# A change to a kernel

A Trainium2 kernel in raw Bass. Each change is traced through the code before it is run; then its result is given, and at the end why.

## The inputs

From the reference program:

~~~python
kernel_name = 'mk_xattn_seq_d4_seqx_r8_eb9bf3'
~~~

The reference program's inputs, by name, type and shape:

~~~text
x: float32 [8, 100, 256]
ctx_1024: float32 [8, 1444, 128]
pos_1xS: int32 [1, 100]
mask_BxS2_bk0: bool [8, 1444]
mask_BxS_ik0: int32 [8, 100]
L0_xattn_ln_q_g: float32 [256]
L0_xattn_ln_q_b: float32 [256]
L0_xattn_Wq: float32 [256, 1024]
L0_xattn_Wkv: float32 [128, 2048]
L0_xattn_Wo: float32 [1024, 256]
L0_xattn_attn_gate: float32 [1]
L0_xattn_ln_ff_g: float32 [256]
L0_xattn_ln_ff_b: float32 [256]
L0_xattn_W1: float32 [256, 1024]
L0_xattn_W2: float32 [1024, 256]
L0_xattn_ff_gate: float32 [1]
L1_xattn_ln_in_w: float32 [256]
L1_xattn_ln_post_attn_w: float32 [256]
L1_xattn_ln_post_cross_w: float32 [256]
L1_xattn_v_qkv: float32 [256, 768]
L1_xattn_l_qkv: float32 [256, 768]
L1_xattn_v_dense: float32 [256, 256]
L1_xattn_l_dense: float32 [256, 256]
L1_xattn_cq_w: float32 [256, 128]
L1_xattn_ckv_w: float32 [128, 256]
L1_xattn_cdense_w: float32 [128, 256]
L1_xattn_v_gate: float32 [256, 688]
L1_xattn_v_up: float32 [256, 688]
L1_xattn_v_down: float32 [688, 256]
L1_xattn_l_gate: float32 [256, 688]
L1_xattn_l_up: float32 [256, 688]
L1_xattn_l_down: float32 [688, 256]
L2_xattn_W_mem: float32 [256, 128]
L2_xattn_W_gate: float32 [256, 512]
L2_xattn_b_gate: float32 [256]
L2_xattn_norm_w: float32 [256]
L3_xattn_W_mem: float32 [256, 128]
L3_xattn_W_gate: float32 [256, 512]
L3_xattn_b_gate: float32 [256]
L3_xattn_norm_w: float32 [256]
~~~

## The kernel

This version passes the check below. Parts that the changes do not touch are left out, as marked.

~~~python
import numpy as np
import concourse.bass as bass
from concourse import mybir
from contextlib import ExitStack
FP32 = mybir.dt.float32
FP32R = mybir.dt.float32r
U8 = mybir.dt.uint8
I32 = mybir.dt.int32
ALU = mybir.AluOpType
ACT = mybir.ActivationFunctionType
AX = mybir.AxisListType
P = 128
B, S, D = 8, 100, 256
T = B * S
HALF = T // 2
C = D // P
# ... lines 17 to 20 left out
HD1, CHD1 = 16, 8
# ... lines 22 to 45 left out
LEAD = 1024
# ... lines 47 to 61 left out
def build_layers(nc, ins, out):
    ctx = ExitStack()
    with ctx:
# ... lines 65 to 71 left out
        work = sb("work", [P, 9160])
# ... lines 73 to 88 left out
        vm = sb("vm", [P, T])
# ... lines 90 to 96 left out
        ps = ctx.enter_context(nc.psum_tensor("ps", [P, 8, 512], FP32))
        mask_u8 = late[:, :].bitcast(U8)
        rot = late[:, 0:P]
        causal = late[0:S, P:P + S]
        rstat = late[0:S, P + S:P + S + 6 * HEADS].rearrange("p (j n) -> p j n", j=2)
        raw = work[:, 0:1536]
        outT = work[:, 1536:3136]
        bias = work[:, 3136:6024].rearrange("p (j k) -> p j k", j=2)
        rbc = work[:, 6024:7048].rearrange("p (j k) -> p j k", j=2)
        diag = work[:, 7048:7560].rearrange("p (j k) -> p j k", j=4)
        qb = work[:, 7560:9160].rearrange("p (j k) -> p j k", j=2)
        raw_narrow = wide[:, 5:7, :].rearrange("p u k -> p (u k)")[:, 0:1536]
        xe = work[:, 1536:4736].rearrange("p (e c t) -> p e c t", e=2, c=C)
# ... lines 110 to 115 stand in the diff
        wo = wflat[:, 0:2048].rearrange("p (c n) -> p c n", c=8)
        w1 = wflat[:, 2048:4096].rearrange("p (c n) -> p c n", c=C)
        w2 = wflat[:, 4096:6144].rearrange("p (c n) -> p c n", c=8)
        wqkv = wflat[:, 6144:9216].rearrange("p (e c n) -> p e c n", e=2, c=C)
        wcq = wflat[:, 9216:9472].rearrange("p (c n) -> p c n", c=C)
        wdn1 = wflat[:, 0:1024].rearrange("p (e c n) -> p e c n", e=2, c=C)
        kbd = wflat[:, 1024:4224].rearrange("p (j h q) -> p j h q", j=2, h=HEADS)
        sself = wflat[0:S, 4224:7424].rearrange("p (j h q) -> p j h q", j=2, h=HEADS)
        wgu = wflat[:, 0:5504].rearrange("p (g e c n) -> p g e c n", g=2, e=2, c=C)
# ... lines 125 to 137 left out
        qk = big[:, 0:4 * T].rearrange("p (c t) -> p c t", c=4)
# ... lines 139 to 144 left out
        hexp = big[:, 0:12 * HALF].rearrange("p (e c t) -> p e c t", e=2, c=FC1)
        mc = big[:, 0:2 * T].rearrange("p (c t) -> p c t", c=C)
        gate = big[:, 2 * T:4 * T].rearrange("p (c t) -> p c t", c=C)
        ctxT = xn
        rotated = work[:, 4736:5536].rearrange("p (j t) -> p j t", j=2)
# ... lines 150 to 156 left out
        VEC = {n: k for k, n in enumerate(
            ["ln_q_g", "ln_q_b", "ln_ff_g", "ln_ff_b", "ln_in", "ln_cross", "ln_post", "n2", "n3", "b2", "b3"])}
        def raw_ctx(l):
            return raw if len(ATTS[l]["groups"]) > 1 else raw_narrow
        def vcol(name, c):
            return vec[:, 2 * VEC[name] + c:2 * VEC[name] + c + 1]
# ... lines 163 to 172 left out
        load_rot = sem("load_rot")
# ... lines 174 to 184 left out
        norm_ok = sem("norm_ok")
        gates_ok = sem("gates_ok")
        DENSE = ["q0", "o0", "f1", "f2", "qk", "rt", "vt", "d1", "cq", "cd", "gu", "dn", "g2", "g3"]
        mm = {n: sem(f"{n}_mm") for n in DENSE}
        ev = {n: sem(f"{n}_ev") for n in DENSE}
        rt_s = sem("rt_s")
        xe_v = sem("xe_v")
        xe_l = sem("xe_l")
# ... lines 193 to 202 left out
        rope = sem("rope")
        sa_kbd = sem("sa_kbd")
        sa_s = sem("sa_s")
        sa_m = sem("sa_m")
# ... lines 207 to 215 left out
        sa_out = sem("sa_out")
        wcv_ok = sem("wcv_ok")
        stored = sem("stored")
        base = [{n: LEAD + B * sum(COUNTS[m][n] for m in range(l)) for n in A} for l in range(5)]
# ... lines 220 to 224 left out
        def wait(eng, l, name, i, j, k=0):
# ... lines 226 to 232 left out
        def plan(a, k, nxt, after_next=False):
# ... lines 234 to 244 left out
            return [(m * a["item_slots"] // n, it) for m, it in enumerate(items)]
# ... lines 246 to 261 left out
        def _(sp):
            for n in STARTED_BY["sync"]:
                sp.sem_inc(A[n], LEAD)
            sp.dma_start(x[:, :, :], ins["xT"]).then_inc(load_x, 16)
            for dst, src in [(vec[:, :], ins["vec"]), (ident[:, :], ins["ident"]),
# ... lines 267 to 270 left out
                sp.dma_start(dst, src).then_inc(load_consts, 16)
# ... lines 272 to 274 left out
            def attention_loads(l, ready):
                narrow = len(ATTS[l]["groups"]) == 1
                def load_ctxT(i, j):
                    wait(sp, l, "t_lo" if narrow else "n_lo", i, j - 1, 1)
                    carry_wait(sp, "loads")
                    sp.dma_start(raw[:, 0:SK], ins["ctxT"][bass.ds(sp.snap(i * 2 + j), 1), :, :]
                                 .rearrange("o p k -> p (o k)")).then_inc(A["raw_t"], 16)
                def load_queries(i, j):
                    b = sp.snap(i * 2 + j)
                    ready()
# ... lines 285 to 337 left out
            attention_loads(0, lambda: sp.wait_ge(ev["q0"], 16))
# ... lines 339 to 346 left out
            sp.dma_start(rot, ins["rot"]).then_inc(load_rot, 16)
            sp.dma_start(causal, ins["causal"]).then_inc(load_rot, 16)
# ... lines 349 to 354 left out
            attention_loads(1, lambda: sp.wait_ge(ev["cq"], 2))
# ... lines 356 to 361 left out
                sp.dma_start(wdown[:, e, 0:FC1 - 1, :], ins["down"][e, 0:(FC1 - 1) * P, :]
                             .rearrange("(c p) n -> p c n", p=P)).then_inc(load_down, 16)
                sp.dma_start(wdown[0:FF1 % P, e, FC1 - 1, :], ins["down"][e, (FC1 - 1) * P:FF1, :])\
                  .then_inc(load_down, 16)
            for l in (2, 3):
                if l == 2:
                    sp.wait_ge(mm["cd"], 4)
                else:
                    sp.wait_ge(mm["g2"], 4)
# ... lines 371 to 378 stand in the diff
        def _(pe):
            for n in STARTED_BY["tensor"]:
                pe.sem_inc(A[n], LEAD)
            pe.sem_inc(sa_ctt, LEAD)
            pe.sem_inc(sa_s, LEAD)
            pe.sem_inc(sa_c, LEAD)
            def bank(t, m):
                return ps[:, 4 * t + m % 4, 0:HALF]
            def half(ap, t):
                return ap[:, t * HALF:(t + 1) * HALF]
            def norm(n, centre):
                if centre:
                    for t in range(2):
                        if n == 0:
                            pe.wait_ge(load_x, 16)
                            pe.wait_ge(consts, 1)
                        else:
                            pe.wait_ge(ev["o0"], 2 * t + 2)
                        for c in range(C):
                            last = pe.matmul(bank(t, 0), ones[:, :], half(x[:, c, :], t), start=c == 0, stop=c == C - 1)
                        last.then_inc(mean_mm, 1)
                for t in range(2):
                    pe.wait_ge(squared, 2 * n + t + 1)
                    for c in range(C):
                        last = pe.matmul(bank(t, 1), ones[:, :], half(xn[:, c, :], t), start=c == 0, stop=c == C - 1)
                    last.then_inc(var_mm, 1)
            def dense(name, tiles, operands, ready):
                for t in range(2):
                    ready(t)
                    for m in range(tiles):
                        if m >= 4:
                            pe.wait_ge(ev[name], t * tiles + m - 3)
                        ops = operands(t, m)
                        rows = ops[0][0].shape[1]
                        for n, (w, v) in enumerate(ops):
                            last = pe.matmul(bank(t, m)[0:rows, :], w, v, start=n == 0, stop=n == len(ops) - 1)
                        last.then_inc(mm[name], 1)
            def attention(l):
# ... lines 417 to 420 left out
                def q_piece(i, j, xq):
# ... lines 422 to 431 left out
                    dst = ps[:, xq % 3, :]
                    if l == 0:
                        h0, h1 = a["q_pieces"][xq]
                        for n in range(h0, h1):
                            h = head_at(n)
                            r = DH0 * (h % 2)
                            last = pe.matmul(dst[:, (n - h0) * S:(n - h0 + 1) * S], wk0[r:r + DH0, h // 2, :],
                                             qb[r:r + DH0, p, (h // 2) * S:(h // 2 + 1) * S], start=True, stop=True)
                    elif l == 1:
                        last = pe.matmul(dst[:, 0:c1 - c0], wck, qbd1[:, c0:c1], start=True, stop=True)
                    else:
                        for c in range(C):
                            last = pe.matmul(dst[:, 0:S], wmem[:, c, :], qb[:, p, c * S:(c + 1) * S],
                                             start=c == 0, stop=c == C - 1)
                    last.then_inc(A["q_mm"], 1)
                def s_piece(i, j, g, u, jj):
# ... lines 448 to 463 left out
                    dst = ps[0:m, jj, 0:k1 - k0]
                    for r, (w, v) in enumerate([(qhi, thi), (qhi, tlo), (qlo, thi)]):
                        last = pe.matmul(dst, w[:, p, col:col + m], v[:, p, k0:k1], start=r == 0, stop=r == 2)
                    last.then_inc(A["s_mm"], 1)
                def t_tile(i, j, k, c):
# ... lines 469 to 472 left out
                    dst = ps[:, 3 + tt % ring, :]
                    off = 0
                    for ch in tiles[c]:
                        kr, ks = chunk_rows(ch), chunk_start(ch)
                        for u, rows in enumerate(groups[k]):
                            src = wide[0:rows, slot_of(a, k, u, j), ks:ks + kr]
                            last = pe.transpose(dst[0:kr, off:off + rows], src, ident[0:rows, 0:rows])
                            off += rows
                    last.then_inc(A["t_mm"], 1)
                def pv_tile(i, j, k, c):
# ... lines 483 to 489 left out
                    for n, ch in enumerate(tiles[c]):
                        kr = chunk_rows(ch)
                        for r, (lh, rh) in enumerate([(nhi, pthi), (nhi, ptlo), (nlo, pthi)]):
# ... lines 493 to 496 left out
                def rb(i, j, k):
# ... lines 498 to 503 left out
                    for u, rows in enumerate(groups[k]):
# ... lines 505 to 534 left out
                def step(i, j, k, nxt, before=None, after_next=False):
                    last = k == ngr - 1
                    items = plan(a, k, nxt, after_next)
                    for s in range(nt + 2):
# ... lines 539 to 545 left out
                        if before is not None and s - a["c_slot"] in range(a["c_pieces"]):
# ... lines 547 to 580 left out
            norm(0, True)
            def ready(t):
                pe.wait_ge(norm_ok, 2 * t + 2)
                if t == 0:
                    pe.wait_ge(load_w0, 48)
                    pe.wait_ge(cossin_ok, 1)
            dense("q0", 8, lambda t, m: [(wq[:, c, m * P:(m + 1) * P], half(xn[:, c, :], t)) for c in range(C)], ready)
            pe.wait_ge(ev["q0"], 16)
            attention(0)
            def ready(t):
                pe.wait_ge(A["c_ev"], done(0, "c_ev"))
                pe.wait_ge(load_wo, 16)
            dense("o0", 2, lambda t, m: [(wo[:, c, m * P:(m + 1) * P], half(big8[:, c, :], t)) for c in range(8)], ready)
            norm(1, True)
            def ready(t):
                pe.wait_ge(norm_ok, 4 + 2 * t + 2)
                pe.wait_ge(load_w12, 32)
            dense("f1", 8, lambda t, m: [(w1[:, c, m * P:(m + 1) * P], half(xn[:, c, :], t)) for c in range(C)], ready)
            def ready(t):
                pe.wait_ge(ev["f1"], 8 * t + 8)
            dense("f2", 2, lambda t, m: [(w2[:, c, m * P:(m + 1) * P], half(big8[:, c, :], t)) for c in range(8)], ready)
            norm(2, False)
            def experts(w, t, m, n=P):
                return [(w[:, e, c, m * P:m * P + n], half(xe[:, e, c, :], t)) for e in range(2) for c in range(C)]
            def ready(t):
# ... lines 606 to 623 stand in the diff
                    pe.wait_ge(sa_m, i * 8 + (LEAD + 4 * (j - 1) + n + 1))
                    last = pe.matmul(ps[0:S, n, 0:4 * S], qsb[:, j % 2, n // 2, :], kbd[:, j % 2, 4 * n:4 * n + 4, :],
                                     start=True, stop=True)
                    last.then_inc(sa_s, 1)
            def sa_transposes(i, j):
                pe.wait_ge(sa_e, i * 2 + (LEAD + j + 1))
                for n in range(4):
                    pe.wait_ge(sa_pt, i * 8 + (LEAD + 4 * j + n - 1))
                    for h in range(4):
# ... lines 633 to 635 left out
            def sa_values(i, j):
                pe.wait_ge(sa_pt, i * 8 + (LEAD + 4 * j + 4))
                pe.wait_ge(sa_ct, i * 2 + (LEAD + j))
                for h in range(HEADS):
                    last = pe.matmul(ps[0:S, 6, h * HD1:(h + 1) * HD1], ptself[:, h, :],
                                     vtok[:, bass.ds(i * 2 + j, 1), h * HD1:(h + 1) * HD1].rearrange("p o d -> p (o d)"),
                                     start=True, stop=True)
                last.then_inc(sa_c, 1)
            def sa_turn(i, j):
                pe.wait_ge(sa_ct, i * 2 + (LEAD + j + 1))
                pe.wait_ge(sa_out, i * 2 + (LEAD + j))
                for c in range(C):
                    last = pe.transpose(ps[:, 7, c * S:(c + 1) * S], ctok[:, c * P:(c + 1) * P], ident[0:S, 0:S])
                last.then_inc(sa_ctt, 1)
            sa_scores(0, 0)
            sa_scores(0, 1)
            sa_transposes(0, 0)
            sa_values(0, 0)
            with pe.Fori(0, B // 2 - 1) as i:
                for j in (1, 2):
                    sa_scores(i, j + 1)
                    sa_transposes(i, j)
                    sa_turn(i, j - 1)
                    sa_values(i, j)
            sa_transposes(B // 2 - 1, 1)
            sa_turn(B // 2 - 1, 0)
            sa_values(B // 2 - 1, 1)
            sa_turn(B // 2 - 1, 1)
            def ready(t):
                pe.wait_ge(xe_l, 2 + t + 1)
                pe.wait_ge(load_d1, 32)
# ... lines 667 to 673 stand in the diff
            pe.wait_ge(load_w1att, 32)
            attention(1)
            def ready(t):
                pe.wait_ge(A["c_ev"], done(1, "c_ev"))
                pe.wait_ge(load_cd, 16)
            dense("cd", 2, lambda t, m: [(wcd[:, m * P:(m + 1) * P], half(cT, t))], ready)
            norm(4, False)
            for t in range(2):
                if t == 0:
                    pe.wait_ge(load_gu, 64)
                pe.wait_ge(xe_l, 4 + t + 1)
                for m in range(FC1):
# ... lines 686 to 688 left out
                    for g in range(2):
                        for n in range(4):
                            e, c = n // 2, n % 2
                            last = pe.matmul(ps[0:rows, 4 * t + (2 * m + g) % 4, 0:HALF],
                                             wgu[:, g, e, c, m * P:m * P + rows], half(xe[:, e, c, :], t),
# ... lines 694 to 697 left out
                pe.wait_ge(ev["gu"], t * FC1 + FC1)
                for m in range(C):
                    for n in range(2 * FC1):
                        e, c = n // FC1, n % FC1
                        rows = min(P, FF1 - c * P)
                        last = pe.matmul(bank(t, m), wdown[0:rows, e, c, m * P:(m + 1) * P], hexp[0:rows, e, c, :],
                                         start=n == 0, stop=n == 2 * FC1 - 1)
                    last.then_inc(mm["dn"], 1)
            for l in (2, 3):
                name = f"g{l}"
                pe.wait_ge(load_w23, 48 * (l - 1))
# ... lines 709 to 715 stand in the diff
                dense(name, 2, lambda t, m: [(wgate[:, n, m * P:(m + 1) * P], half((x if n < 2 else mc)[:, n % 2, :], t))
                                             for n in range(4)], ready)
                norm(l + 3, False)
        @block.scalar
        def _(act):
            for n in STARTED_BY["scalar"]:
                act.sem_inc(A[n], LEAD)
            act.sem_inc(sa_e, LEAD)
            act.sem_inc(sa_pt, LEAD)
            act.sem_inc(sa_out, LEAD)
            def bank(t, m):
                return ps[:, 4 * t + m % 4, 0:HALF]
            def tok(ap, t):
                return ap[:, :, t * HALF:(t + 1) * HALF]
            def norm(n, centre, eps):
                for t in range(2):
                    if centre:
                        act.wait_ge(centred, 2 * n + t + 1)
                        src = xc
                    else:
                        x_ready(n, t)
                        src = x
                    act.activation(tok(xn, t), tok(src, t), ACT.Square).then_inc(squared, 1)
                for t in range(2):
                    act.wait_ge(var_mm, 2 * n + t + 1)
                    act.activation(rstd[:, t * HALF:(t + 1) * HALF], bank(t, 1), ACT.Sqrt, bias=eps[:, 0:1],
                                   scale=1.0 / D)\
                       .then_inc(std_ok, 1)
            def x_ready(n, t):
                if n == 2:
                    act.wait_ge(ev["f2"], 2 * t + 2)
                elif n == 3:
                    act.wait_ge(ev["d1"], 2 * t + 2)
                elif n == 4:
                    act.wait_ge(ev["cd"], 2 * t + 2)
                else:
                    act.wait_ge(fuse, 4 * (n - 5) + 2 * t + 2)
            def attention(l):
# ... lines 754 to 756 left out
                scale = 1.0 if l < 2 else D ** -0.5
                def q_hi(i, j, xq):
                    wait(act, l, "q_mm", i, j, xq + 1)
                    c0, c1 = q_cols(a, xq)
                    act.activation(qhi[:, j % 2, c0:c1], ps[:, xq % 3, 0:c1 - c0], ACT.Copy, scale=scale)\
                       .then_inc(A["q_hi"], 1)
                def p_exp(i, j, g, u):
# ... lines 764 to 766 left out
                    act.activation(wide[0:m, s, :], wide[0:m, s, :], ACT.Exp, bias=negmax[0:m, s:s + 1], scale=-1.0,
                                   accum_out=den[0:m, s:s + 1]).then_inc(A["p_exp"], 1)
                def pt_hi(i, j, k, c):
# ... lines 770 to 774 left out
                    act.activation(pthi[0:kr, tt % ring, 0:w], ps[0:kr, 3 + tt % ring, 0:w], ACT.Copy)\
                       .then_inc(A["pt_hi"], 1)
                def rb_out(i, j, k):
# ... lines 778 to 781 left out
                    act.activation(rbc[:, g_par, 0:w], ps[:, 7, 0:w], ACT.Copy).then_inc(A["rb_sb"], 1)
                def c_out(i, j, xq):
                    b = i * 2 + j
                    wait(act, l, "c_mm", i, j, xq + 1)
                    if l == 0:
                        dst, w = big8[:, 4 * xq:4 * xq + 4, bass.ds(b * S, S)], 4
                    elif l == 1:
                        dst, w = cT[:, bass.ds(b * S, S)].unsqueeze(1), 1
                    else:
                        dst, w = mc[:, :, bass.ds(b * S, S)], 2
                    act.activation(dst, ps[:, 7, 0:w * S].rearrange("p (c t) -> p c t", c=w), ACT.Copy)\
                       .then_inc(A["c_ev"], 1)
                def step(i, j, k, nxt, before=None, after_next=False):
# ... lines 795 to 797 left out
                    for s in range(nt + 2):
# ... lines 799 to 806 left out
                        if before is not None and s - a["c_slot"] in range(a["c_pieces"]):
# ... lines 808 to 839 left out
            norm(0, True, eps5)
            act.wait_ge(consts, 2)
            for t in range(2):
                for m in range(8):
                    act.wait_ge(mm["q0"], 8 * t + m + 1)
                    act.activation(big8[:, m, t * HALF:(t + 1) * HALF], bank(t, m), ACT.Copy, scale=DH0 ** -0.5)\
                       .then_inc(ev["q0"], 1)
            attention(0)
            norm(1, True, eps5)
            for t in range(2):
                for m in range(8):
                    act.wait_ge(mm["f1"], 8 * t + m + 1)
                    act.activation(big8[:, m, t * HALF:(t + 1) * HALF], bank(t, m), ACT.Gelu).then_inc(ev["f1"], 1)
            norm(2, False, eps6)
# ... lines 854 to 860 stand in the diff
            def sa_exp(i, j):
                act.wait_ge(sa_sub, i * 2 + (LEAD + j + 1))
                act.activation(sself[:, j % 2, :, :], sself[:, j % 2, :, :], ACT.Exp).then_inc(sa_e, 1)
            def sa_copies(i, j):
                for n in range(4):
                    act.wait_ge(sa_t, i * 8 + (4 * j + n + 1))
                    if n == 0:
                        act.wait_ge(sa_c, i * 2 + (LEAD + j))
                    act.activation(ptself[:, 4 * n:4 * n + 4, :], ps[0:S, 4 + n % 2, 0:4 * S]
                                   .rearrange("p (h q) -> p h q", h=4), ACT.Copy).then_inc(sa_pt, 1)
            def sa_result(i, j):
                act.wait_ge(sa_ctt, i * 2 + (LEAD + j + 1))
                act.activation(ctxT[:, :, bass.ds((i * 2 + j) * S, S)],
                               ps[:, 7, 0:2 * S].rearrange("p (c t) -> p c t", c=C), ACT.Copy).then_inc(sa_out, 1)
# ... lines 875 to 885 left out
            norm(3, False, eps6)
            for t in range(2):
                act.wait_ge(mm["cq"], t + 1)
                act.activation(cq[:, t * HALF:(t + 1) * HALF], bank(t, 0), ACT.Copy, scale=float(np.float32(CHD1 ** -0.5)))\
                   .then_inc(ev["cq"], 1)
            attention(1)
            norm(4, False, eps6)
            for t in range(2):
                for m in range(FC1):
# ... lines 895 to 898 left out
                    act.activation(gsilu[0:rows, m % 2, :], ps[0:rows, 4 * t + (2 * m) % 4, 0:HALF], ACT.Silu)\
                       .then_inc(gu_silu, 1)
            for l in (2, 3):
                attention(l)
                name = f"g{l}"
                for t in range(2):
                    for m in range(C):
                        act.wait_ge(mm[name], 2 * t + m + 1)
                        act.activation(gate[:, m, t * HALF:(t + 1) * HALF], bank(t, m), ACT.Sigmoid,
                                       bias=vcol(f"b{l}", m)).then_inc(ev[name], 1)
                norm(l + 3, False, eps6)
        @block.vector
        def _(dve):
            for n in STARTED_BY["vector"]:
                dve.sem_inc(A[n], LEAD)
            for s_ in (sa_m, sa_x, sa_sub, sa_den, sa_ct):
                dve.sem_inc(s_, LEAD)
            steps = [0]
            def chain(ins):
                steps[0] += 1
                ins.then_inc(norm_step, 1)
                dve.wait_ge(norm_step, steps[0])
            def bank(t, m):
                return ps[:, 4 * t + m % 4, 0:HALF]
            def tok(ap, t):
# ... lines 924 to 930 stand in the diff
                        dve.scalar_tensor_tensor(tok(xc, t), both(bank(t, 0)), -1.0 / D, tok(x, t), ALU.mult, ALU.add)\
                           .then_inc(centred, 1)
                src = xc if centre else x
                for t in range(2):
# ... lines 935 to 947 stand in the diff
                        dve.wait_ge(mm[name], 2 * t + m + 1)
                        xs = x[:, m, t * HALF:(t + 1) * HALF]
                        if gcol is None:
                            dve.tensor_tensor(xs, bank(t, m), xs, ALU.add).then_inc(ev[name], 1)
# ... lines 952 to 962 stand in the diff
                nu = sum(len(g) for g in groups)
                nt, ngr = len(tiles), len(groups)
                scale = 1.0 if l < 2 else D ** -0.5
                def t_hi(i, j):
                    wait(dve, l, "s_mm", i, j - 1, 0)
                    wait(dve, l, "raw_t", i, j, 16)
                    dve.tensor_copy(thi[:, j % 2, :], raw[:, 0:SK]).then_inc(A["t_hi"], 1)
                def n_hi(i, j):
# ... lines 971 to 973 left out
                def t_lo(i, j):
                    wait(dve, l, "t_hi", i, j, 1)
                    dve.tensor_tensor(tlo[:, j % 2, :], raw[:, 0:SK], thi[:, j % 2, :].bitcast(FP32), ALU.subtract)\
                       .then_inc(A["t_lo"], 1)
                def make_bias(i, j):
                    if l == 0:
                        wait(dve, l, "raw_m", i, j, 16)
                        dve.tensor_scalar(bias[:, j % 2, :], mask_u8, BIG, -BIG, ALU.mult, ALU.add)\
                           .then_inc(A["bias"], 1)
                def q_lo(i, j, xq):
                    c0, c1 = q_cols(a, xq)
                    wait(dve, l, "q_hi", i, j, xq + 1)
                    dve.scalar_tensor_tensor(qlo[:, j % 2, c0:c1], ps[:, xq % 3, 0:c1 - c0], scale,
                                             qhi[:, j % 2, c0:c1].bitcast(FP32), ALU.mult, ALU.subtract)\
                       .then_inc(A["q_lo"], 1)
                def s_neg(i, j, g, u, jj):
# ... lines 990 to 1001 left out
                    dve.tensor_tensor_reduce(out=wide[0:m, s, k0:k1], in0=ps[0:m, jj, 0:k1 - k0],
                                             in1=bias[0:m, j % 2 if l == 0 else 0, k0:k1], scale=-1.0, scalar=FMAX,
                                             op0=ALU.add, op1=ALU.min, accum_out=negmin3[0:m, s, jj:jj + 1])\
# ... lines 1005 to 1015 left out
                def pt_lo(i, j, k, c):
# ... lines 1017 to 1020 left out
                    dve.tensor_tensor(ptlo[0:kr, tt % ring, 0:w], ps[0:kr, 3 + tt % ring, 0:w],
                                      pthi[0:kr, tt % ring, 0:w].bitcast(FP32), ALU.subtract).then_inc(A["pt_lo"], 1)
                def o_ev(i, j, k):
# ... lines 1024 to 1030 left out
                    dve.tensor_tensor(outT[:, c0:c0 + w], ps[:, 6, 0:w], rbc[:, g_par, 0:w], ALU.mult)\
# ... lines 1032 to 1089 left out
                            step(i, j, k, True, True)
                for j in range(2):
                    for k in range(ngr):
                        step(B // 2 - 1, j, k, j == 0)
            dve.wait_ge(cossin_mm, 1)
            dve.tensor_copy(cossin[:, :, :], ps[:, 7, 0:2 * S].rearrange("p (n s) -> p n s", n=2)).then_inc(cossin_ok, 1)
            norm(0, True, "ln_q_g", "ln_q_b")
            attention(0)
            dve.wait_ge(gates_ok, 1)
# ... lines 1099 to 1106 stand in the diff
                    q4 = qk[:, m, t * HALF:(t + 1) * HALF].rearrange("p (b s) -> p b s", s=S)
                    r4 = rotated[:, n % 2, :].rearrange("p (b s) -> p b s", s=S)
                    cos4 = cossin[:, 0, :].unsqueeze(1).to_broadcast([P, 4, S])
                    sin4 = cossin[:, 1, :].unsqueeze(1).to_broadcast([P, 4, S])
                    dve.wait_ge(mm["rt"], n + 1)
                    if n >= 2:
                        dve.wait_ge(rope, 2 * (n - 1))
                    dve.tensor_tensor(r4, bank(t, m).rearrange("p (b s) -> p b s", s=S), sin4, ALU.mult).then_inc(rt_s, 1)
# ... lines 1115 to 1125 stand in the diff
                for n in range(4):
                    dve.wait_ge(sa_s, i * 8 + (LEAD + 4 * j + n + 1))
                    if n == 0:
                        dve.wait_ge(sa_pt, i * 8 + (LEAD + 4 * j - 4))
                    dve.tensor_tensor(s_[:, 4 * n:4 * n + 4, :],
                                      ps[0:S, n, 0:4 * S].rearrange("p (h q) -> p h q", h=4),
                                      causal.unsqueeze(1).to_broadcast([S, 4, S]), ALU.add).then_inc(sa_m, 1)
                dve.wait_ge(sa_m, i * 8 + (LEAD + 4 * j + 4))
                dve.tensor_reduce(smax, s_, AX.X, ALU.max).then_inc(sa_x, 1)
                dve.wait_ge(sa_x, i * 2 + (LEAD + j + 1))
                dve.tensor_tensor(s_, s_, smax.unsqueeze(2).to_broadcast([S, HEADS, S]), ALU.subtract).then_inc(sa_sub, 1)
            def sa_norm(i, j):
                ssum, srec = rstat[:, j % 2, HEADS:2 * HEADS], rstat[:, j % 2, 2 * HEADS:3 * HEADS]
                dve.wait_ge(sa_e, i * 2 + (LEAD + j + 1))
                dve.tensor_reduce(ssum, sself[:, j % 2, :, :], AX.X, ALU.add).then_inc(sa_den, 1)
                dve.wait_ge(sa_den, i * 4 + (LEAD + 2 * j + 1))
                dve.reciprocal(srec, ssum).then_inc(sa_den, 1)
                dve.wait_ge(sa_den, i * 4 + (LEAD + 2 * j + 2))
                dve.wait_ge(sa_ctt, i * 2 + (LEAD + j))
                dve.wait_ge(sa_c, i * 2 + (LEAD + j + 1))
                dve.tensor_tensor(ctok.rearrange("p (h d) -> p h d", h=HEADS),
                                  ps[0:S, 6, 0:D].rearrange("p (h d) -> p h d", h=HEADS),
                                  srec.unsqueeze(2).to_broadcast([S, HEADS, HD1]), ALU.mult).then_inc(sa_ct, 1)
            sa_soft(0, 0)
            with dve.Fori(0, B // 2 - 1) as i:
                for j in range(2):
                    sa_soft(i, j + 1)
                    sa_norm(i, j)
# ... lines 1154 to 1166 stand in the diff
                    rows = min(P, FF1 - m * P)
                    dve.wait_ge(mm["gu"], 2 * n + 2)
                    dve.wait_ge(gu_silu, n + 1)
                    if n >= 1:
                        dve.wait_ge(ev["gu"], n)
                    dve.tensor_tensor(hgu[0:rows, :], ps[0:rows, 4 * t + (2 * m + 1) % 4, 0:HALF],
                                      gsilu[0:rows, m % 2, :], ALU.mult).then_inc(gu_h, 1)
                for m in range(C):
                    dve.wait_ge(mm["dn"], 2 * t + m + 1)
                    xs = x[:, m, t * HALF:(t + 1) * HALF]
                    dve.tensor_tensor(xs, bank(t, m), xs, ALU.add).then_inc(ev["dn"], 1)
            for l in (2, 3):
                attention(l)
                name = f"g{l}"
                for t in range(2):
                    for m in range(C):
                        dve.wait_ge(ev[name], 2 * t + m + 1)
                        gs = gate[:, m, t * HALF:(t + 1) * HALF]
                        xs = x[:, m, t * HALF:(t + 1) * HALF]
                        chain(dve.tensor_tensor(gs, gs, mc[:, m, t * HALF:(t + 1) * HALF], ALU.mult))
                        if m == 0:
                            dve.wait_ge(mm[name], 2 * t + 2)
                        dve.tensor_tensor(xs, xs, gs, ALU.add).then_inc(fuse, 1)
                norm(l + 3, False, f"n{l}", None, dst=x)
        @block.gpsimd
        def _(pool):
            for n in STARTED_BY["gpsimd"]:
                pool.sem_inc(A[n], LEAD)
            pool.sem_inc(sa_kbd, LEAD)
# ... lines 1196 to 1200 left out
            pool.memset(vm[:, :], 0.0)
# ... lines 1202 to 1205 left out
            pool.tensor_scalar(pos_neg, pos_f, 0.0, float(S), ALU.is_lt, ALU.mult).then_inc(pos_ok, 1)
            pool.wait_ge(pos_ok, 2)
            pool.tensor_tensor(pos_f, pos_f, pos_neg, ALU.add).then_inc(pos_ok, 1)
            pool.wait_ge(pos_ok, 3)
            pool.tensor_scalar(pos_f, pos_f, 0.0, float(S - 1), ALU.max, ALU.min).then_inc(pos_ok, 1)
            pool.wait_ge(pos_ok, 4)
            pool.tensor_scalar(onehot, pos_f[0:S, :], vec[0:S, 22:23], None, ALU.is_equal).then_inc(pos_ok, 1)
            pool.tensor_scalar(tt_one.rearrange("p b s -> p (b s)"), tt_i, 1.0, None, ALU.is_equal).then_inc(vm_step, 1)
            pool.wait_ge(vm_step, 1)
            pool.tensor_tensor(vm[:, :].rearrange("p (b s) -> p b s", b=B)[:, :, 0:S - 1],
# ... lines 1216 to 1226 stand in the diff
                ngr = len(groups)
                def t_lo(i, j):
                    wait(pool, l, "t_hi", i, j, 1)
                    pool.tensor_tensor(tlo[:, j % 2, :], raw[:, 0:SK], thi[:, j % 2, :].bitcast(FP32), ALU.subtract)\
                        .then_inc(A["t_lo"], 1)
                def n_lo(i, j):
                    wait(pool, l, "n_hi", i, j, 1)
                    pool.tensor_tensor(nlo[:, j % 2, :, :], raw_ctx(l).rearrange("p (c d) -> p c d", c=CHUNKS),
                                       nhi[:, j % 2, :, :].bitcast(FP32), ALU.subtract).then_inc(A["n_lo"], 1)
                def make_qbd(i, j):
                    if l == 1:
                        wait(pool, l, "q_mm", i, j, 0)
                        wait(pool, l, "q_in", i, j, 16)
                        pool.tensor_tensor(qbd1.rearrange("p (h q) -> p h q", h=HEADS),
                                           qb[:, j % 2, 0:S].unsqueeze(1).to_broadcast([P, HEADS, S]),
                                           hmask16[:, :].unsqueeze(2).to_broadcast([P, HEADS, S]), ALU.mult)\
                            .then_inc(A["qbd"], 1)
                def make_diag(i, j, g, u):
# ... lines 1245 to 1249 left out
                    pool.tensor_tensor(diag[0:m, u, 0:m], ident[0:m, 0:m], rdn[0:m, s:s + 1].to_broadcast([m, m]),
                                       ALU.mult).then_inc(A["diag"], 1)
# ... lines 1252 to 1266 left out
                    t_lo(0, 0)
                n_lo(0, 0)
                for u in range(len(groups[0])):
                    make_diag(0, 0, 0, u)
                with pool.Fori(0, B // 2 - 1) as i:
                    for j in range(2):
                        for k in range(ngr):
                            step(i, j, k, True)
                for j in range(2):
# ... lines 1276 to 1282 stand in the diff
                pool.tensor_copy(qsb[:, j, :, :], qk[:, 0:C, now])
                for c in range(C):
                    ins_ = pool.tensor_tensor(kbd[:, j, 8 * c:8 * c + 8, :],
                                              qk[:, 2 + c, now].unsqueeze(1).to_broadcast([P, 8, S]),
                                              hmask8[:, :].unsqueeze(2).to_broadcast([P, 8, S]), ALU.mult)
                ins_.then_inc(sa_kbd, 1)
            pool.wait_ge(rope, 16)
# ... lines 1290 to 1296 stand in the diff
            pool.tensor_copy(watt[:, 0:16 * (P + CHD1)].rearrange("p (h n) -> p h n", h=HEADS)[:, :, 0:CHD1],
                             wcv.rearrange("p (h d) -> p h d", h=HEADS)).then_inc(wcv_ok, 1)
# ... lines 1299 to 1305 stand in the diff
                for m in range(FC1):
                    n = t * FC1 + m
                    rows = min(P, FF1 - m * P)
                    pool.wait_ge(gu_h, n + 1)
                    pool.tensor_tensor(hexp[0:rows, 0, m, :], hgu[0:rows, :], vm[0:rows, t * HALF:(t + 1) * HALF],
                                       ALU.mult).then_inc(gu_v, 1)
                    pool.wait_ge(gu_v, n + 1)
                    pool.tensor_tensor(hexp[0:rows, 1, m, :], hgu[0:rows, :], hexp[0:rows, 0, m, :],
                                       ALU.subtract).then_inc(ev["gu"], 1)
            for l in (2, 3):
# ... lines 1316 to 1322 stand in the diff
def _columns(v):
    return v.reshape(C, P).T
def _chunks(w):
    return w.reshape(-1, P, w.shape[1]).transpose(1, 0, 2)
def _constants():
    f = np.float32
    d = np.arange(P) % HD1
    rot = np.zeros((P, P), f)
    rot[(np.arange(P) // HD1) * HD1 + (d + HD1 // 2) % HD1, np.arange(P)] = 1
    inv = (f(1.0) / f(10000.0) ** (np.arange(0, HD1, 2).astype(f) / f(HD1))).astype(f)
    ang = np.outer(np.arange(S).astype(f), inv).astype(f)[:, d % (HD1 // 2)]
    sign = np.where(d < HD1 // 2, f(-1), f(1))
    return dict(
        ident=np.eye(P, dtype=f), rot=rot, postab=np.concatenate([np.cos(ang), np.sin(ang) * sign], 1).astype(f),
        hmask8=(np.arange(P)[:, None] // HD1 == np.arange(8)[None]).astype(f),
        hmask16=(np.arange(P)[:, None] // CHD1 == np.arange(HEADS)[None]).astype(f),
        causal=np.where(np.tril(np.ones((S, S), bool)), f(0), f(-BIG)).astype(f))
def kernel(**inputs):
# ... lines 1341 to 1350 left out
    arrays = dict(
        xT=g["x"].reshape(T, D).T.reshape(C, P, T).transpose(1, 0, 2), ctx=ctx, ctxT=ctx.transpose(0, 2, 1),
# ... lines 1353 to 1376 left out
~~~

## The check

Each version is built for the chip and then run in the instruction-level simulator with its race detector on. The run must end, and the outputs must be finite and agree with the reference within bounds. A version can fail by a data race, a semaphore race, a deadlock, NaN or inf, wrong values, a read of memory that it has not written, or a refusal by the build. The simulator fills memory that was never written with NaN and refuses most reads of bytes that still belong to an earlier tile.

## Change 1, to the kernel above

~~~diff
--- before.py
+++ after.py
@@ -110,6 +110,7 @@
         xn = work[:, 4736:6336].rearrange("p (c t) -> p c t", c=C)
         xc = work[:, 6336:7936].rearrange("p (c t) -> p c t", c=C)
         rstd = work[:, 7936:8736]
+        rmask = work[:, 6336:7136].rearrange("p (e t) -> p e t", e=2)
         vtok = work[0:S, 6336:8384].rearrange("p (b d) -> p b d", b=B)
         wflat = wide[:, :, :].rearrange("p u k -> p (u k)")
         wq = wflat[:, 0:2048].rearrange("p (c n) -> p c n", c=C)
@@ -371,8 +372,8 @@
                 sp.dma_start(wmem, ins["wmem"][l - 2]).then_inc(load_w23, 16)
                 sp.dma_start(wmemT, ins["wmemT"][l - 2]).then_inc(load_w23, 16)
                 sp.dma_start(wgate, ins["wgate"][l - 2]).then_inc(load_w23, 16)
-                attention_loads(l, (lambda: sp.wait_ge(ev["dn"], 4)) if l == 2 else (lambda: sp.wait_ge(norm_ok, 24)))
-            sp.wait_ge(norm_ok, 28)
+                attention_loads(l, (lambda: sp.wait_ge(ev["dn"], 4)) if l == 2 else (lambda: sp.wait_ge(norm_ok, 16)))
+            sp.wait_ge(norm_ok, 20)
             sp.dma_start(out, x[:, :, :]).then_inc(stored, 16)
             sp.wait_ge(stored, 16)
         @block.tensor
@@ -606,18 +607,17 @@
                 pe.wait_ge(xe_l, t + 1)
                 pe.wait_ge(load_qkv, 48)
             dense("qk", 4, lambda t, m: experts(wqkv, t, m), ready)
+            def ready(t):
+                pe.wait_ge(ev["qk"], 4 * t + 4)
+                pe.wait_ge(load_rot, 32)
+            dense("rt", 4, lambda t, m: [(rot, half(qk[:, m, :], t))], ready)
             for b in range(B):
-                if b % 4 == 0:
-                    pe.wait_ge(ev["qk"], 4 * (b // 4) + 4)
+                pe.wait_ge(rt_s, b + 1)
                 for n in range(4):
                     e, c = n // 2, n % 2
                     last = pe.matmul(ps[0:S, b, 0:D], xe[:, e, c, b * S:(b + 1) * S], wqkv[:, e, c, 2 * D:3 * D],
                                      start=n == 0, stop=n == 3)
                 last.then_inc(mm["vt"], 1)
-            def ready(t):
-                pe.wait_ge(ev["vt"], 4 * t + 4)
-                pe.wait_ge(load_rot, 32)
-            dense("rt", 4, lambda t, m: [(rot, half(qk[:, m, :], t))], ready)
             def sa_scores(i, j):
                 pe.wait_ge(sa_kbd, i * 2 + (LEAD + j + 1))
                 for n in range(4):
@@ -667,7 +667,7 @@
             dense("d1", 2, lambda t, m: experts(wdn1, t, m), ready)
             norm(3, False)
             def ready(t):
-                pe.wait_ge(norm_ok, 12 + 2 * t + 2)
+                pe.wait_ge(norm_ok, 8 + 2 * t + 2)
             dense("cq", 1, lambda t, m: [(wcq[:, c, :], half(xn[:, c, :], t)) for c in range(C)], ready)
             pe.wait_ge(ev["cq"], 2)
             pe.wait_ge(wcv_ok, 1)
@@ -709,7 +709,7 @@
                 if l == 2:
                     pe.wait_ge(ev["dn"], 4)
                 else:
-                    pe.wait_ge(norm_ok, 24)
+                    pe.wait_ge(norm_ok, 16)
                 attention(l)
                 def ready(t):
                     pe.wait_ge(A["c_ev"], done(l, "c_ev"))
@@ -854,7 +854,8 @@
             for t in range(2):
                 for m in range(4):
                     act.wait_ge(mm["qk"], 4 * t + m + 1)
-                    act.activation(qk[:, m, t * HALF:(t + 1) * HALF], bank(t, m), ACT.Copy).then_inc(ev["qk"], 1)
+                    act.activation(qk[:, m, t * HALF:(t + 1) * HALF], bank(t, m), ACT.Copy,
+                                   scale=HD1 ** -0.5 if m < C else 1.0).then_inc(ev["qk"], 1)
             for b in range(B):
                 act.wait_ge(mm["vt"], b + 1)
                 act.activation(vtok[:, b, :], ps[0:S, b, 0:D], ACT.Copy).then_inc(ev["vt"], 1)
@@ -924,7 +925,9 @@
                 return ap[:, :, t * HALF:(t + 1) * HALF]
             def both(ap):
                 return ap.unsqueeze(1).to_broadcast([P, C, HALF])
-            def norm(n, centre, g, bvec, dst=xn):
+            def half(ap, c, t):
+                return ap[:, c, t * HALF:(t + 1) * HALF]
+            def norm(n, centre, g, bvec, dst=xn, experts=False):
                 if centre:
                     for t in range(2):
                         dve.wait_ge(mean_mm, 2 * n + t + 1)
@@ -935,13 +938,23 @@
                     r = rstd[:, t * HALF:(t + 1) * HALF]
                     dve.wait_ge(std_ok, 2 * n + t + 1)
                     chain(dve.reciprocal(r, r))
-                    chain(dve.tensor_tensor(tok(dst, t), tok(src, t), both(r), ALU.mult))
+                    if experts:
+                        rv, rl = rmask[:, 0, :], rmask[:, 1, :]
+                        chain(dve.tensor_tensor(rv, r, vm[:, t * HALF:(t + 1) * HALF], ALU.mult))
+                        chain(dve.tensor_tensor(rl, r, rv, ALU.subtract))
+                        for e, re in enumerate((rv, rl)):
+                            for c in range(C):
+                                last = dve.scalar_tensor_tensor(xe[:, e, c, t * HALF:(t + 1) * HALF], half(src, c, t),
+                                                                vcol(g, c), re, ALU.mult, ALU.mult)
+                            last.then_inc((xe_v, xe_l)[e], 1)
+                        continue
                     for c in range(C):
-                        d = dst[:, c, t * HALF:(t + 1) * HALF]
-                        if bvec is None:
-                            dve.tensor_scalar(d, d, vcol(g, c), None, ALU.mult).then_inc(norm_ok, 1)
-                        else:
-                            dve.tensor_scalar(d, d, vcol(g, c), vcol(bvec, c), ALU.mult, ALU.add).then_inc(norm_ok, 1)
+                        d = half(dst, c, t)
+                        last = dve.scalar_tensor_tensor(d, half(src, c, t), vcol(g, c), r, ALU.mult, ALU.mult)
+                        if bvec is not None:
+                            chain(last)
+                            last = dve.tensor_scalar(d, d, vcol(bvec, c), None, ALU.add)
+                        last.then_inc(norm_ok, 1)
             def residual(name, gcol=None):
                 for t in range(2):
                     for m in range(C):
@@ -952,11 +965,6 @@
                         else:
                             dve.scalar_tensor_tensor(xs, bank(t, m), tgate[:, gcol:gcol + 1], xs, ALU.mult, ALU.add)\
                                .then_inc(ev[name], 1)
-            def expert_tokens(n, src, src_ready):
-                for t in range(2):
-                    src_ready(t)
-                    dve.tensor_tensor(tok(xe[:, 0, :, :], t), tok(src, t), both(vm[:, t * HALF:(t + 1) * HALF]), ALU.mult)\
-                       .then_inc(xe_v, 1)
             def attention(l):
                 a = ATTS[l]
                 groups, tiles, ring = a["groups"], a["tiles"], a["ring"]
@@ -1099,8 +1107,7 @@
             residual("o0", 0)
             norm(1, True, "ln_ff_g", "ln_ff_b")
             residual("f2", 1)
-            norm(2, False, "ln_in", None)
-            expert_tokens(0, xn, lambda t: dve.wait_ge(norm_ok, 8 + 2 * t + 2))
+            norm(2, False, "ln_in", None, experts=True)
             for t in range(2):
                 for m in range(4):
                     n = 4 * t + m
@@ -1115,11 +1122,7 @@
                     dve.tensor_tensor(q4, q4, cos4, ALU.mult).then_inc(rope, 1)
                     dve.wait_ge(rope, 2 * n + 1)
                     dve.wait_ge(rt_s, n + 1)
-                    if m < 2:
-                        chain(dve.tensor_tensor(q4, q4, r4, ALU.add))
-                        dve.tensor_scalar(q4, q4, HD1 ** -0.5, None, ALU.mult).then_inc(rope, 1)
-                    else:
-                        dve.tensor_tensor(q4, q4, r4, ALU.add).then_inc(rope, 1)
+                    dve.tensor_tensor(q4, q4, r4, ALU.add).then_inc(rope, 1)
             def sa_soft(i, j):
                 s_ = sself[:, j % 2, :, :]
                 smax = rstat[:, j % 2, 0:HEADS]
@@ -1154,13 +1157,15 @@
             sa_soft(B // 2 - 1, 1)
             sa_norm(B // 2 - 1, 0)
             sa_norm(B // 2 - 1, 1)
-            expert_tokens(1, ctxT, lambda t: dve.wait_ge(sa_out, LEAD + 4 * t + 4))
+            for t in range(2):
+                dve.wait_ge(sa_out, LEAD + 4 * t + 4)
+                dve.tensor_tensor(tok(xe[:, 0, :, :], t), tok(ctxT, t), both(vm[:, t * HALF:(t + 1) * HALF]), ALU.mult)\
+                   .then_inc(xe_v, 1)
             residual("d1")
             norm(3, False, "ln_cross", None)
             attention(1)
             residual("cd")
-            norm(4, False, "ln_post", None)
-            expert_tokens(2, xn, lambda t: dve.wait_ge(norm_ok, 16 + 2 * t + 2))
+            norm(4, False, "ln_post", None, experts=True)
             for t in range(2):
                 for m in range(FC1):
                     n = t * FC1 + m
@@ -1216,11 +1221,6 @@
                                tt_one[:, :, 0:S - 1], tt_one[:, :, 1:S], ALU.mult).then_inc(consts, 1)
             def tok(ap, t):
                 return ap[:, :, t * HALF:(t + 1) * HALF]
-            def expert_tokens(n, src):
-                for t in range(2):
-                    pool.wait_ge(xe_v, 2 * n + t + 1)
-                    pool.tensor_tensor(tok(xe[:, 1, :, :], t), tok(src, t), tok(xe[:, 0, :, :], t), ALU.subtract)\
-                        .then_inc(xe_l, 1)
             def attention(l):
                 a = ATTS[l]
                 groups = a["groups"]
@@ -1276,7 +1276,6 @@
                     for k in range(ngr):
                         step(B // 2 - 1, j, k, j == 0)
             attention(0)
-            expert_tokens(0, xn)
             def make_kbd(i, j):
                 now = bass.ds((i * 2 + j) * S, S)
                 pool.wait_ge(sa_s, i * 8 + (LEAD + 4 * j - 4))
@@ -1290,7 +1289,10 @@
             with pool.Fori(0, B // 2) as i:
                 for j in range(2):
                     make_kbd(i, j)
-            expert_tokens(1, ctxT)
+            for t in range(2):
+                pool.wait_ge(xe_v, 2 + t + 1)
+                pool.tensor_tensor(tok(xe[:, 1, :, :], t), tok(ctxT, t), tok(xe[:, 0, :, :], t), ALU.subtract)\
+                    .then_inc(xe_l, 1)
             pool.wait_ge(load_w1att, 32)
             pool.memset(watt[:, 0:2048], 0.0).then_inc(wcv_step, 1)
             pool.wait_ge(wcv_step, 1)
@@ -1299,7 +1301,6 @@
             pool.wait_ge(ev["cq"], 2)
             pool.memset(bias[:, 0, :], 0.0).then_inc(bias_zero, 1)
             attention(1)
-            expert_tokens(2, xn)
             for t in range(2):
                 if t == 1:
                     pool.wait_ge(mm["dn"], 2)
@@ -1316,7 +1317,7 @@
                 if l == 2:
                     pool.wait_ge(mm["gu"], 4 * FC1)
                 else:
-                    pool.wait_ge(norm_ok, 24)
+                    pool.wait_ge(norm_ok, 16)
                 pool.memset(bias[:, 0, :], 0.0).then_inc(bias_zero, 1)
                 attention(l)
     return nc
~~~

### Trace

1. Hunks in order.
   - `rmask` is added at `work[:, 6336:7136]`.
   - SP: the l=3 and final `norm_ok` thresholds go from 24 and 28 to 16 and 20.
   - PE: `rt` moves ahead of `vt`. `vt` now waits `rt_s`, and the `ev["vt"]` wait is gone.
   - PE: the `cq` threshold falls from base 12 to 8, and the l=3 wait becomes 16.
   - ACT: the qk copy gains a scale for m < 2.
   - DVE: `norm` gets `half`, a fused multiply and an `experts` branch that writes `xe`, `xe_v` and `xe_l`. `expert_tokens` is removed.
   - DVE: norm 2 and norm 4 use `experts=True`. The scaling after rope is dropped. The middle expert split is written inline.
   - Pool: expert splits 0 and 2 are removed, split 1 is inlined, and the l=3 wait becomes 16.

2. `norm_ok` count. Norm 0 gives 4 and norm 1 gives 8. Norm 2 takes `continue` and gives none. Norm 3 reaches 12, and `cq` waits 10 and 12. Norm 4 gives none, norm 5 reaches 16 and norm 6 reaches 20. The printed waits 16 and 20 match. With `bvec`, the first result goes through `chain` and only the final `tensor_scalar` increments `norm_ok`, so there is still one increment per c.

3. Space and overlap of `rmask`. Its 800 columns are two rows of HALF=400. It overlaps `xc` (unused in uncentred norms 2 and 4), `rbc`/`diag` (attention data, finished before `residual("o0")` and `residual("cd")`), and `vtok` at 6336. Could ACT write `vtok` while DVE still reads `rmask`? `vtok[b=0]` needs `mm["vt"]` 1. That needs `rt_s` 1, which DVE issues after norm 2 on its strict FIFO queue. This is ordered. `rstd` starts at 7936 and is not touched by `rmask`.

4. DVE neighbours in the experts branch. `reciprocal`, `rv` and `rl` are each followed by a `chain` wait, so the read-after-write cases are closed. At t=1, `rv` is rewritten after the t=0 multiplies read it. The t=1 `chain(dve.reciprocal(r, r))` is queued behind those reads on a FIFO engine and is waited for first. The new `scalar_tensor_tensor` has two SBUF tensors and a [P,1] scalar, all starting at partition 0, which is legal.

5. `xe_v`/`xe_l` counts. For t=0 and 1, DVE raises both to 2. The middle split has DVE raise `xe_v` to 3 and 4, and Pool waits 3 and 4 and raises `xe_l` to 3 and 4. Norm 4 has DVE raise `xe_l` to 5 and 6. Can DVE's fifth increment meet PE's wait for 4? DVE reaches norm 4 only after `mm["d1"]`, and PE issues `d1` after `xe_l` 3 and 4. Pool's third follows `xe_v` 3, which comes after DVE's second `xe_l`. The two incrementing engines are ordered.

6. Values. (x·g)·(r·v) and (x·g)·(r−r·v) equal the old products with masks 0 and 1, up to rounding. Scaling q by HD1^-0.5 = 0.25 before the rotation is linear and exact. The qk copy scales m=0,1, the q tiles, because C=2. `rope` still receives two increments per n, so 16 remains right.

7. `xn` in norm 2 now keeps the squares. `rotated` overlaps `xn`, but DVE writes it after `std_ok`, which followed the variance matmuls. `ctxT` is written later. No printed reader expects normalised `xn` there.

8. The reorder, `rt` side. `rt` at t=0 writes banks 0–3 after `ev["qk"]` 4, and at t=1 banks 4–7 after 8. ACT has finished reading those banks. DVE's in-place rotation of `qk` tile n starts after `mm["rt"]` n+1.

9. The reorder, `vt` side. `vt` b writes `ps[0:S, b, 0:D]`, bank b, after `pe.wait_ge(rt_s, b + 1)`. `rt_s` b+1 follows DVE's read of bank 4t+m = b. For b=0 that is bank 0 after `rt_s` 1, for b=4 bank 4 after 5, and for b=7 bank 7 after 8. The entry is covered.

10. The reorder, exit side. ACT reads bank b in `act.activation(vtok[:, b, :], ps[0:S, b, 0:D], ACT.Copy).then_inc(ev["vt"], 1)`. Which wait keeps the next writer of banks 0–3 behind those reads? Formerly `pe.wait_ge(ev["vt"], 4 * t + 4)` did, at 4 and 8. That line is removed, and no printed line now waits on `ev["vt"]`.

11. The next writer is `sa_scores(0, 0)`, writing `ps[0:S, n, 0:4 * S]` for n=0..3, the same partitions 0–99 and banks.
    - Its wait on `sa_m` is for LEAD−4+n+1, so LEAD−3 up to LEAD, already met by the DVE's initial LEAD.
    - Its wait on `sa_kbd` is for LEAD+1. Pool gives that after `pool.wait_ge(rope, 16)` and a `sa_s` wait of LEAD−4.
    - `rope` 16 comes from DVE, whose rotation loop waits on `mm["rt"]`, `rope` and `rt_s` only. `mm["rt"]` carries ACT's progress up to `ev["qk"]`, which precedes every vt copy in ACT's program.

    So no path leads from ACT's reads of banks 0–3 to these matmuls.

12. Does another PE wait on ACT lie in between? `rt_s` is DVE's. The bodies of `sa_scores`, `make_kbd` and the rotation loop are printed whole across diff and listing, so none is hidden. PE's own order covers vt against scores, but not ACT's read. The Trainium skill's PSUM page says TensorE and ScalarE on one bank and quadrant must be kept apart by a semaphore, and that the chip does not arbitrate.

13. Later consumers. `sa_transposes` uses banks 4 and 5 after `sa_e`, and `sa_values` uses bank 6 and `vtok` after `sa_pt`. ACT gives both after its vt copies on a FIFO queue, so these are ordered. The fault is confined to the early scores in banks 0–3.

14. `wqkv` is now read by `vt` while Pool may write `kbd` (1024:4224), which is disjoint from 6144:9216. `sself` (4224:7424) overlaps `wqkv`, but DVE writes it after `sa_s`, which PE raises after `vt`. The place of `qsb` is left out.

15. Weighing. Counts, values and `rmask` close. The removed `ev["vt"]` wait leaves ACT's reads of banks 0–3 and the first score matmuls unordered on every schedule, even if timing usually separates them. Nothing hangs before that point. The forecast is that the race detector reports ScalarE's read against TensorE's write in PSUM.

Verdict before the run: it fails with a data race (chance of passing: 6 in 100).

### Result

The version failed with a data race.

~~~text
PsumBankConflict: PSUM bank conflict (core 0): PE WRITE(ps) and the earlier Activation READ(ps) both use PSUM bank 0, partitions 0-31, and nothing orders them: the earlier instruction is Activation instruction #638 and engine PE is only synchronized with Activation instructions through #637.
Prior Instruction I-9881 : ACT Activation wait:S[vt_mm]>=1 out=[dt.float32@work_set+6336:[[9160, 100], [1, 256]]] in=[dt.float32@ps_set:[[4096, 100], [1, 256]], 0, 1, 0] func=ActivationFunctionType.Copy  update:S[vt_ev]++1
Current Instruction I-3774 :  PE Matmult wait:S[sa_m]>=1021 out=[dt.float32@ps_set:[[4096, 100], [1, 400]]] in=[dt.float32@wide_set+1024:[[10108, 128], [1, 400]], dt.float32@big_set+3200:[[6400, 128], [1, 100]]] start_tensor_calc=True stop_tensor_calc=True tile_size=(128, 128) tile_position=(0, 0)  update:S[sa_s]++1
~~~

## Trying a fix

Step 10 found the lost `pe.wait_ge(ev["vt"], 4 * t + 4)` and step 11 its victim: ACT's `vt_mm` 1 read and PE's `sa_m` 1021 (LEAD−3) matmul on bank 0. One `ev["vt"]` wait for 8 before `sa_scores(0, 0)` covers banks 0–3 and every other copy.

~~~diff
--- before.py
+++ after.py
@@ -648,4 +648,5 @@
                     last = pe.transpose(ps[:, 7, c * S:(c + 1) * S], ctok[:, c * P:(c + 1) * P], ident[0:S, 0:S])
                 last.then_inc(sa_ctt, 1)
+            pe.wait_ge(ev["vt"], 8)
             sa_scores(0, 0)
             sa_scores(0, 1)
~~~

ACT raises `ev["vt"]` once per bank copy, eight in all, so 8 puts every read before the first score matmul. These copies need only `mm["vt"]`, which PE has already issued, so no cycle arises. The reorder, `rmask` and counts stay as traced. The remaining risk lies in left-out loads or in a second fault behind this early one, in norm 4 or the later attentions; the printed counts 16 and 20 close. Chance of passing: 88 in 100.

The patched version passed the check.

The run confirms that the patch cures the fault, and with it that no second fault shows in the simulator; the patched version was not run on a chip. The whole change stays. The threshold 8 asks slightly more than banks 0–3 need: 4 covers them, and by step 13 later waits already order the other four copies. So the wait for 8 also puts the first scores behind those four copies, which the rule does not ask.

## Why change 1 failed

The rule that decides is on the Trainium skill's PSUM page: TensorE and ScalarE may not use one bank and quadrant at once, so a semaphore has to order them. Before the change, `rt` followed `vt`, and its waits on `ev["vt"]` for 4 and then 8 held PE behind ACT's copies. On a chip the order is missing too: if the two accesses overlapped, that page gives a `PSUM_COLLISION` error and wrong data.

The trace in hindsight. The forecast for the change was right. Steps 10 and 11 decided it: the removed wait, then the `sa_m` wait, already met by DVE's initial LEAD, and the `sa_kbd` wait, which carries ACT's progress only up to `ev["qk"]`. Recounted and holding: `norm_ok` 12, 16 and 20, `xe_l` 2, 4 and 6, and the match of `rt_s` b+1 to bank b. Step 14 left the place of `qsb` open because its line is left out; the message shows the score matmul's `qsb` operand in `big` from column 3200, past the 3200 columns of `qk`.

To carry over. When two matmul phases that share PSUM banks swap order, list every wait that went with the moved block. Then check that the next writer of each bank is still ordered, by a wait of its own or through a chain of waits, after the evacuating engine's last read, and that the moved phase is ordered after the earlier reads of the banks it writes.
